# A change to a kernel

A Trainium2 kernel in raw Bass. Each change is traced through the code before it is run; then its result is given, and at the end why.

## The inputs

From the reference program:

~~~python
kernel_name = 'mk_seq_postln_d1_jaxref_r8_d94f27'
~~~

The reference program's inputs, by name, type and shape:

~~~text
L0_attn_hidden_states: float32 [1, 1024, 512]
L0_attn_in_proj_w: float32 [18560, 512]
L0_attn_conv_w: float32 [10240, 1, 4]
L0_attn_conv_b: float32 [10240]
L0_attn_dt_bias: float32 [128]
L0_attn_A_log: float32 [128]
L0_attn_D: float32 [128]
L0_attn_norm_w: float32 [8192]
L0_attn_out_proj_w: float32 [512, 8192]
L0_ffn_weight: float32 [512, 512]
L0_ffn_bias: float32 [512]
~~~

## The kernel

This version passes the check below. Parts that the changes do not touch are left out, as marked.

~~~python
from contextlib import ExitStack
import concourse.bass as bass
import concourse.mybir as mybir
import numpy as np
F32 = mybir.dt.float32
BF16 = mybir.dt.bfloat16
ALU = mybir.AluOpType
ACT = mybir.ActivationFunctionType
AX_X = mybir.AxisListType.X
P = 128
L, HID, NH, HD, G, NS, KC = 1024, 512, 128, 64, 8, 128, 4
DIN = NH * HD
NCH = L // P
KH = HID // P
UPG = DIN // G // P
HPG = NH // G
UNITS = G * UPG
# ... lines 18 to 38 left out
PROLOGUE_ITEMS = ["b", "c", "x", "cb", "bn"]
ITEMS_PER_GROUP = sum(len(bank_items(v, False, False)) for v in range(UPG))
BANK_BASE = (len(PROLOGUE_ITEMS) + sum(len(bank_items(v, True, False)) for v in range(UPG))
             - ITEMS_PER_GROUP)
EPILOGUE_ITEMS = ["a", "var"] + ["o"] * 4
def bank_count(g, v, item, first, last, nth=0):
    base = len(PROLOGUE_ITEMS) if first else ITEMS_PER_GROUP * g + BANK_BASE
    before = sum(len(bank_items(u, first, last)) for u in range(v))
    if v == UPG:
        return base + before + EPILOGUE_ITEMS.index(item) + nth + 1
    return base + before + bank_items(v, first, last).index(item) + 1
class Event:
    def __init__(self, sem, per=1, start=0):
        self.sem, self.per, self.start = sem, per, start
    def at(self, n, i=None):
        i = self.per if i is None else i + 1
        return self.per * (n - self.start) + i
def build(nc, a):
    with ExitStack() as ctx:
# ... lines 58 to 61 left out
        def sem(name):
            return ctx.enter_context(nc.semaphore(name))
# ... lines 64 to 68 left out
        raw = sb("raw", [P, 2 * HID])
        rawo = sb("rawo", [P, HID])
        ws = sb("ws", [P, 2, 2, 2, HID], BF16)
        wo = sb("wo", [P, 2, UPG, HID], BF16)
        ys = sb("ys", [P, 2, UPG, L], BF16)
        bcraw = sb("bcraw", [P, HID])
        par = sb("par", [P, 4, 8])
        bcpar = sb("bcpar", [P, 2, 5])
        xpad = sb("xpad", [P, PAD + L])
        xT = sb("xT", [P, 2, L])
# ... lines 79 to 88 left out
        xsf = sb("xsf", [P, L])
        xdf = sb("xdf", [P, L])
        xs = sb("xs", [P, 2, NCH, P], BF16)
        xd = sb("xd", [P, 2, NCH, P], BF16)
        st = sb("st", [P, NCH, P])
        sts = sb("sts", [P, 2, NCH, P], BF16)
        eb = sb("eb", [P, L])
        yt = sb("yt", [P, L])
        ssq = sb("ssq", [P, L])
        csg = sb("csg", [SELK, L], BF16)
        hp = sb("hp", [P, 4, NCH, HPG])
# ... lines 100 to 103 left out
        ones = sb("ones", [P, 1])
        eps = sb("eps", [P, 1])
        sd = sb("sd", [P, NCH])
        rstd = sb("rstd", [P, NCH])
        small = sb("small", [P, 16])
        pa = [psum("pa0", 512), psum("pa1", 512)]
        pb = psum("pb", L)
        pc = [psum("pc0", 512), psum("pc1", 512)]
        pd = psum("pd", L)
        bank_full = [sem("bank0_full"), sem("bank1_full")]
# ... lines 114 to 120 stand in the diff
        bcw_hi, bcw_split = sem("bcw_hi"), sem("bcw_split")
        conv = event("conv", 3, -1)
        x_ready = event("x_ready", 1, -1)
        bc_conv, bc_silu = sem("bc_conv"), sem("bc_silu")
        bc_hi, bc_lo = sem("bc_hi"), sem("bc_lo")
        ct_ready = sem("ct_ready")
        xtr = event("xtr")
        xs_f, xd_f = event("xs_f"), event("xd_f")
        xs_hi, xs_lo = event("xs_hi"), event("xs_lo")
        xd_hi, xd_lo = event("xd_hi"), event("xd_lo")
        pc_full = event("pc_full", 6)
        relu = event("relu", 4)
        expd = event("expd", 4)
        ebd = event("ebd", 2)
        glm, gl_hi, gl_lo = event("glm", 4), event("gl_hi", 4), event("gl_lo", 4)
        states = event("states")
        scan = event("scan", NCH - 1)
        st_hi, st_lo = event("st_hi"), event("st_lo")
        ydiag = event("ydiag", 4)
        yoff = event("yoff")
        y_off, y_diag, y_sum, y_gate = (event("y_off"), event("y_diag"), event("y_sum"),
# ... lines 142 to 152 left out
        hp_dram, cs_dram = a["hp_dram"], a["cs_dram"]
# ... lines 154 to 165 left out
        T = [acc[:].rearrange("p c n -> p (c n)")[:, i * L:(i + 1) * L] for i in range(4)]
# ... lines 167 to 193 left out
        def _(sp):
            def before():
                for dst, src in ((identf[:], a["identf"]), (identb[:], a["identb"]),
                                 (tri[:], a["tri"]), (e127, a["e127"]), (sel[:], a["sel"]),
                                 (raw[:, 0:HID], a["dt_w"]),
                                 (dtb, a["dt_bias"].unsqueeze(0).broadcast_to([P, NH])),
                                 (alog, a["A_log"].unsqueeze(0).broadcast_to([P, NH]))):
                    sp.dma_start(dst, src).then_inc(cin, 16)
                sp.dma_start(stage.rearrange("p (k t) -> p k t", k=KH),
                             a["hT"].rearrange("(k p) t -> p k t", p=P)).then_inc(cin2, 16)
                load_bc(0, 0)
            def load_bc(g, i):
                if not (isinstance(g, int) and g == 0 and i == 0):
                    sp.wait_ge(bcw_split, 2 * g + i)
                sp.dma_start(bcraw[:], bc_w[2 * g + i]).then_inc(bcraw_in, 16)
                if i == 0:
                    if not (isinstance(g, int) and g == 0):
                        sp.wait_ge(bc_conv, 6 * g)
                    sp.dma_start(bcpar[:], bc_pars[g]).then_inc(bcpar_in, 16)
            def load_group(g, first=False):
# ... lines 214 to 224 stand in the diff
                    sp.wait_ge(s_dve, 2)
                    for k in range(3):
                        if k:
                            sp.wait_ge(wsplit.sem, k)
                        sp.dma_start(raw[:], w_sets[k]).then_inc(raw_in, 16)
                        if k < 2:
                            sp.dma_start(par[:, k], pars[k]).then_inc(par_in, 16)
                        if k == 1:
                            load_bc(0, 1)
                    sp.wait_ge(s_dve, SETUP_DVE_HP)
                    sp.wait_ge(s_act, 10)
                    sp.dma_start(hp_dram.rearrange("g p k c h -> p g (k c h)"),
                                 hpx.rearrange("p g k c h -> p g (k c h)")).then_inc(s_hp, 16)
                    for i in range(SPLITS):
                        sp.dma_start(cs_dram[:, i * HPG:(i + 1) * HPG, :],
# ... lines 240 to 244 left out
                if v in (0, 3) and not last:
                    load_bc(g + 1, (0, 3).index(v))
                if not (last and v == UPG - 1):
                    sp.wait_ge(wsplit.sem, wsplit.at(n + 1))
                    sp.dma_start(raw[:], w_sets[n + 3]).then_inc(raw_in, 16)
                if not (first and v == 0):
# ... lines 251 to 256 stand in the diff
                sp.dma_start(hid, a["hidden"].rearrange("(c p) n -> p c n", p=P)).then_inc(f_in, 16)
                sp.dma_start(fw, a["ffn_w"].rearrange("(c p) n -> p c n", p=P)).then_inc(f_in, 16)
                sp.dma_start(fbias, a["ffn_bias"].unsqueeze(0).broadcast_to([P, HID])).then_inc(f_in, 16)
                for c in range(NCH):
                    sp.wait_ge(fo_ready, c + 1)
                    sp.dma_start(a["out"][c * P:(c + 1) * P, :], acc[:, c]).then_inc(f_out, 16)
                sp.wait_ge(f_out, 16 * NCH)
            walk(sp, step, before, after)
        @block.tensor
        def _(pe):
# ... lines 267 to 302 left out
            def cb_items(g, count_cb, count_bn):
                pe.wait_ge(bc_lo, 2 * g + 2)
                pe.wait_ge(bc_hi, 2 * g + 2)
                for b in range(2):
# ... lines 307 to 311 left out
                    last.then_inc(bank_full[b], 1)
                for b in range(2):
# ... lines 314 to 317 left out
                    last.then_inc(bank_full[b], 1)
            def step(g, v, prologue=False, first=False, last=False):
                n = UPG * g + v
                if prologue:
                    for i, item in enumerate("bc"):
                        pe.wait_ge(bcw_split, i + 1)
                        for b in range(2):
                            project(bank(b, i + 1), bcw[:, 0], bcw[:, 1], b).then_inc(bank_full[b], 1)
                    pe.wait_ge(wsplit.sem, wsplit.at(-1))
                    for b in range(2):
                        project(bank(b, 3), ws[:, 1, 0, 0], ws[:, 1, 1, 0], b).then_inc(bank_full[b], 1)
                    cb_items(0, 4, 5)
                    return
                def count(item):
                    return bank_count(g, v, item, first, last)
                w = ws[:, v % 2]
                def broadcast(i):
                    b, half = i % 2, i % 2
                    if v == 0 and i == 0:
                        pe.wait_ge(csg_in, 16 * (g + 1))
                    if i >= 2:
                        pe.wait_ge(relu.sem, relu.at(n, i - 2))
                    elif not (first and v == 0):
                        pe.wait_ge(ebd.sem, ebd.at(n - 1, i))
                    h = 2 * v + (i // 2)
                    if i < 4:
                        which = sel[:, h, 0:1].broadcast_to([SELK, P])
                    else:
                        which = sel[:, 2 * v:2 * v + 2].rearrange("k h d -> k (h d)")
                    pe.matmul(pc[b][:], which, csg[:, half * HALF:(half + 1) * HALF],
                              start=True, stop=True).then_inc(pc_full.sem, 1)
                def diagonal(i):
                    head, half = i // 2, i % 2
                    pe.wait_ge(gl_lo.sem, gl_lo.at(n, i))
                    if i == 0:
                        pe.wait_ge(xs_lo.sem, xs_lo.at(n))
                        pe.wait_ge(xs_hi.sem, xs_hi.at(n))
                        if not (first and v == 0):
                            pe.wait_ge(y_diag.sem, y_diag.at(n - 1))
                    r = slice(head * HD, (head + 1) * HD)
                    for c in range(4):
                        k, t = 4 * half + c, slice(c * P, (c + 1) * P)
                        m = three(pd[r, k * P:(k + 1) * P], xs[:, 0, k, r], xs[:, 1, k, r],
                                  gl[:, i, 0, t], gl[:, i, 1, t], True, True)
                    m.then_inc(ydiag.sem, 1)
                def out_tile(b):
                    if b == 0 and v in (1, 5):
                        pe.wait_ge(y_hi.sem, y_hi.at(n - 2))
                        pe.wait_ge(y_lo.sem, y_lo.at(n - 2))
                        pe.wait_ge(wo_lo.sem, wo_lo.at(n - 2))
                    if v in range(1, 5):
                        out_half(bank(b, count("o")), 2 * (v - 1) + b, 4).then_inc(bank_full[b], 1)
                    else:
                        out_half(bank(b, count("a")), 2 * ((v - 5) % UPG) + b,
# ... lines 372 to 389 stand in the diff
                for c in range(NCH):
# ... lines 391 to 399 stand in the diff
                for c in range(NCH - 1):
# ... lines 401 to 407 stand in the diff
                    diagonal(i)
                if v in (2, 4) and not last:
                    i = (2, 4).index(v)
                    pe.wait_ge(bcw_split, 2 * (g + 1) + i + 1)
                    for b in range(2):
                        project(bank(b, count("bc")), bcw[:, 0], bcw[:, 1], b).then_inc(bank_full[b], 1)
# ... lines 414 to 417 left out
            def out_half(out, tile, u0):
                t = slice(tile * P, (tile + 1) * P)
                for u in range(u0, u0 + 4):
                    m = three(out, ys[:, 0, u, t], ys[:, 1, u, t], wo[:, 0, u], wo[:, 1, u],
                              u == u0, u == u0 + 3)
                return m
            def y_from_state(g, v, m):
                pe.wait_ge(st_lo.sem, st_lo.at(m))
                pe.wait_ge(st_hi.sem, st_hi.at(m))
                if v == 1:
                    pe.wait_ge(ct_ready, g + 1)
                for c in range(1, NCH):
                    t = slice(c * P, (c + 1) * P)
                    k = three(pb[:, t], sts[:, 0, c], sts[:, 1, c], cT[:, 0, t], cT[:, 1, t],
                              True, True)
                k.then_inc(yoff.sem, 1)
            def variance(g, count):
                n = UPG * g
                pe.wait_ge(y_ssq.sem, y_ssq.at(n - 1))
                for b in range(2):
# ... lines 438 to 441 left out
                    m.then_inc(bank_full[b], 1)
            def after():
                n = UNITS
                def count(item, nth=0):
                    return bank_count(G - 1, UPG, item, False, True, nth)
                y_from_state(G, 0, n - 1)
                for b in range(2):
                    out_half(bank(b, count("a")), NCH - 2 + b, 0).then_inc(bank_full[b], 1)
# ... lines 450 to 452 left out
                pe.wait_ge(wo_lo.sem, wo_lo.at(n - 1))
                for tile in range(NCH):
                    b = tile % 2
                    out_half(bank(b, count("o", tile // 2)), tile, 4).then_inc(bank_full[b], 1)
# ... lines 457 to 479 left out
        def _(act):
            A = act.activation
            def before():
# ... lines 483 to 485 left out
                A(ws[:, 0, 0, 0], raw[:, 0:HID], ACT.Copy).then_inc(s_act, 1)
# ... lines 487 to 492 left out
                A(csp[:, 0], pb[:], ACT.Copy).then_inc(s_act, 1)
# ... lines 494 to 500 left out
            def set_hi(k, parity):
                act.wait_ge(raw_in, 16 * (k + 1))
                A(ws[:, parity, 0], raw[:].rearrange("p (a n) -> p a n", a=2),
                  ACT.Copy).then_inc(w_hi, 1)
# ... lines 505 to 507 left out
            def bc_conv_in(b, i, count, g):
                act.wait_ge(bank_full[b], count)
# ... lines 510 to 512 left out
            def bc_take(g, i, count, n, first):
                if n is not None:
                    act.wait_ge(conv.sem, conv.at(n))
# ... lines 516 to 525 left out
            def x_take(k, vk, count, b):
                if b == 0:
                    act.wait_ge(par_in, 16 * (k + 1))
                act.wait_ge(bank_full[b], count)
                A(xpad[:, PAD + b * HALF:PAD + (b + 1) * HALF], pa[b][:], ACT.Copy)
                A(xT[:, vk % 2, b * HALF:(b + 1) * HALF], pa[b][:], ACT.Identity,
                  bias=par[:, vk % 4, KC:KC + 1],
                  scale=par[:, vk % 4, KC - 1:KC]).then_inc(bank_free[b], 1)
            def wo_high(m, vm):
                act.wait_ge(rawo_in, 16 * (m + 1))
                A(wo[:, 0, vm], rawo[:], ACT.Identity, scale=par[:, vm % 4, 6:7]).then_inc(wo_hi.sem, 1)
            def keep_half(b, tile, count):
                act.wait_ge(bank_full[b], count)
                A(accg[:, tile], pa[b][:], ACT.Copy).then_inc(bank_free[b], 1)
            def bn_take(count):
                for b in range(2):
                    act.wait_ge(bank_full[b], count)
                    A(bnat[:, b].rearrange("p c n -> p (c n)"), pa[b][:].bitcast(BF16),
                      ACT.Copy).then_inc(bank_free[b], 1)
            def gate_parts(m, vm):
                act.wait_ge(y_gate.sem, y_gate.at(m))
                A(ys[:, 0, vm], yt[:], ACT.Copy).then_inc(y_hi.sem, 1)
                A(eb[:], yt[:], ACT.Square).then_inc(y_sq.sem, 1)
            def spread(g, count):
                for b in range(2):
                    act.wait_ge(bank_full[b], count)
                    A(sd[:, 4 * b:4 * b + 4], pa[b][:, 0:4], ACT.Sqrt, bias=eps[:],
                      scale=1.0 / (DIN // G)).then_inc(bank_free[b], 1)
            def step(g, v, prologue=False, first=False, last=False):
                n = UPG * g + v
                if prologue:
# ... lines 557 to 559 left out
                    act.wait_ge(bank_full[1], 1)
# ... lines 561 to 568 left out
                    act.wait_ge(conv.sem, conv.at(-1))
                    A(xT[:, 0], xT[:, 0], ACT.Silu).then_inc(x_ready.sem, 1)
                    bn_take(5)
                    return
                def count(item):
                    return bank_count(g, v, item, first, last)
                def decay(i):
                    b, head, half = i % 2, i // 2, i % 2
                    act.wait_ge(pc_full.sem, pc_full.at(n, i))
                    if i >= 2:
                        act.wait_ge(gl_lo.sem, gl_lo.at(n, i - 2))
                    elif not (first and v == 0):
                        act.wait_ge(gl_lo.sem, gl_lo.at(n - 1, i + 2))
                    for c in range(4):
                        m = A(ex[:, b, c * P:(c + 1) * P], pc[b][:, c * P:(c + 1) * P], ACT.Relu,
                              bias=hp[:, 2, 4 * half + c, 2 * v + head:2 * v + head + 1], scale=-1.0)
                    m.then_inc(relu.sem, 1)
                    act.wait_ge(relu.sem, relu.at(n, i))
                    A(ex[:, b], ex[:, b], ACT.Exp, scale=-1.0).then_inc(expd.sem, 1)
                def matrix_hi(i):
                    act.wait_ge(glm.sem, glm.at(n, i))
                    if not (first and v == 0):
                        act.wait_ge(ydiag.sem, ydiag.at(n - 1, i))
                    A(gl[:, i, 0], ex[:, i % 2], ACT.Copy).then_inc(gl_hi.sem, 1)
                x_next = not (last and v == UPG - 1)
                keep = v >= 5 or (v == 0 and not first)
                keep_tile = 2 * ((v - 5) % UPG)
# ... lines 596 to 626 stand in the diff
                    keep_half(1, keep_tile + 1, count("a"))
# ... lines 628 to 633 stand in the diff
                    act.wait_ge(conv.sem, conv.at(n))
                    A(xT[:, (v + 1) % 2], xT[:, (v + 1) % 2], ACT.Silu).then_inc(x_ready.sem, 1)
                if not (first and v == 0):
                    act.wait_ge(y_ssq.sem, y_ssq.at(n - 1))
                for b in range(2):
                    act.wait_ge(pc_full.sem, pc_full.at(n, 4 + b))
                    A(eb[:, b * HALF:(b + 1) * HALF], pc[b][:], ACT.Exp).then_inc(ebd.sem, 1)
                act.wait_ge(scan.sem, scan.at(n))
                if not (first and v == 0):
                    act.wait_ge(yoff.sem, yoff.at(n - 1))
                A(sts[:, 0, 1:].rearrange("p c n -> p (c n)"),
                  st[:, 1:].rearrange("p c n -> p (c n)"), ACT.Copy).then_inc(st_hi.sem, 1)
                if v in (2, 4) and not last:
                    bc_take(g + 1, (2, 4).index(v), count("bc"), n, False)
                if v == 0 and not first:
                    spread(g, count("var"))
                if v == UPG - 1 and not last:
                    bn_take(count("bn"))
            def after():
# ... lines 653 to 660 stand in the diff
                spread(G, count("var"))
                for c in range(2 * NCH):
                    act.wait_ge(f_var, c + 1)
                    A(small[:, 15:16], small[:, 7:8], ACT.Sqrt, bias=eps[:]).then_inc(f_sd, 1)
            walk(act, step, before, after)
        @block.vector
        def _(dve):
# ... lines 668 to 672 left out
            def before():
                dve.wait_ge(s_act, 1)
                dve.tensor_tensor(hs[:, 1].rearrange("p k t -> p (k t)"), stage,
                                  hs[:, 0].rearrange("p k t -> p (k t)"), ALU.subtract).then_inc(s_dve, 1)
                dve.wait_ge(s_act, 2)
                made[0] = 1
                chain(dve.tensor_tensor(ws[:, 0, 1, 0], raw[:, 0:HID], ws[:, 0, 0, 0], ALU.subtract))
                dve.wait_ge(s_pe, 1)
                chain(dve.tensor_tensor(chunks(T[0]), chunks(pb[:]), over_chunks(dtb), ALU.add))
# ... lines 682 to 690 left out
                chain(dve.scalar_tensor_tensor(T[1], T[1], 1.0, T[2], ALU.add, ALU.mult))
                chain(dve.tensor_scalar(T[0], T[0], 0.0, None, ALU.max))
                chain(dve.scalar_tensor_tensor(T[0], T[1], 2.0, T[0], ALU.mult, ALU.add))
                chain(dve.scalar_tensor_tensor(chunks(T[1]), chunks(T[0]), -1.0, over_chunks(alog),
                                               ALU.mult, ALU.mult))
# ... lines 696 to 702 left out
                chain(dve.tensor_tensor(T[3], pd[:], T[2], ALU.subtract))
                assert made[0] == SETUP_DVE_DIFF
                chain(dve.tensor_tensor(res1, pb[:], csp[:, 0], ALU.subtract))
                assert made[0] == SETUP_DVE_R1
                dve.wait_ge(s_act, 9)
                chain(dve.tensor_tensor(res2, res1, csp[:, 1], ALU.subtract))
                assert made[0] == SETUP_DVE_R2
                chain(dve.tensor_copy(by_group(0), chunk_group_head(T[0])))
                chain(dve.tensor_tensor(by_group(1), chunk_group_head(T[0]), chunk_group_head(T[3]),
# ... lines 712 to 728 stand in the diff
                conv_taps(bcT[:], bcpar[:, i], bc_conv, 3 * (2 * g + i))
            def cb_take(g, count):
                for b in range(2):
                    dve.wait_ge(bank_full[b], count)
                    m = dve.tensor_tensor(cbm[:, 4 * b:4 * b + 4],
                                          pa[b][:].rearrange("p (c n) -> p c n", c=4),
                                          tri[:].unsqueeze(1).broadcast_to([P, 4, P]), ALU.mult)
                    m.then_inc(bank_free[b], 1)
            def ct_take(g):
                dve.wait_ge(bc_lo, 2 * g + 2)
                dve.wait_ge(bc_hi, 2 * g + 2)
                dve.tensor_copy(cT[:].rearrange("p s t -> p (s t)"),
                                cnext[:].rearrange("p s t -> p (s t)")).then_inc(ct_ready, 1)
            def gate_diag(m, vm):
                if not (isinstance(m, int) and m == 0):
                    dve.wait_ge(y_sq.sem, y_sq.at(m - 1))
                    dve.wait_ge(y_lo.sem, y_lo.at(m - 1))
# ... lines 746 to 766 stand in the diff
                dve.tensor_tensor(yt[:], yt[:], zT[:], ALU.mult).then_inc(y_gate.sem, 1)
            def add_out(tile, b, count):
                dve.wait_ge(bank_full[b], count)
                dve.tensor_tensor(accg[:, tile], accg[:, tile], pa[b][:], ALU.add).then_inc(bank_free[b], 1)
                dve.wait_ge(bank_free[b], count)
                dve.scalar_tensor_tensor(acc[:, tile], accg[:, tile], rstd[:, tile:tile + 1],
                                         acc[:, tile], ALU.mult, ALU.add).then_inc(acc_sum, 1)
# ... lines 774 to 778 left out
            def step(g, v, prologue=False, first=False, last=False):
                n = UPG * g + v
                if prologue:
                    bc_conv_of(0, 0, 1)
                    bc_conv_of(0, 1, 2)
                    x_conv(-1, -1, 3)
                    cb_take(0, 4)
                    ct_take(0)
                    return
                def count(item):
                    return bank_count(g, v, item, first, last)
                x_next = not (last and v == UPG - 1)
                started = not (first and v == 0)
                add = v in range(1, 5) and not first
                def times(kind, dst, ev, used):
                    if started:
                        dve.wait_ge(used.sem, used.at(n - 1))
                    dve.tensor_tensor(dst[:].rearrange("p (c h d) -> p c h d", c=NCH, h=2),
                                      pb[:].rearrange("p (c h d) -> p c h d", c=NCH, h=2),
                                      hp[:, kind, :, 2 * v:2 * v + 2].unsqueeze(3)
                                      .broadcast_to([P, NCH, 2, HD]), ALU.mult).then_inc(ev.sem, 1)
                def times_hi(part, src, ready, hi, used):
                    dve.wait_ge(ready.sem, ready.at(n))
                    if started:
                        dve.wait_ge(used.sem, used.at(n - 1))
                    dve.tensor_copy(part[:, 0].rearrange("p c n -> p (c n)"), src[:]).then_inc(hi.sem, 1)
                def matrix(i):
                    dve.wait_ge(expd.sem, expd.at(n, i))
                    dve.tensor_tensor(ex[:, i % 2], ex[:, i % 2],
                                      cbm[:, 4 * (i % 2):4 * (i % 2) + 4].rearrange("p c n -> p (c n)"),
                                      ALU.mult).then_inc(glm.sem, 1)
                def matrix_lo(i):
                    dve.wait_ge(gl_hi.sem, gl_hi.at(n, i))
                    dve.tensor_tensor(gl[:, i, 1], ex[:, i % 2], gl[:, i, 0],
# ... lines 813 to 858 stand in the diff
                        m = dve.scalar_tensor_tensor(
# ... lines 860 to 865 stand in the diff
                    cb_take(g + 1, count("cb"))
            def after():
                n = UNITS
# ... lines 869 to 875 stand in the diff
                made[0] = 0
                def link(m):
                    chain(m, f_chain)
                A, B, C, D = xsf[:, 0:HID], xsf[:, HID:], xdf[:, 0:HID], xdf[:, HID:]
                X1, Y = yt[:, 0:HID], yt[:, HID:]
                def quantise(out, sem_out):
# ... lines 882 to 884 left out
                    link(dve.tensor_tensor(D, C, B, ALU.subtract))
                    dve.tensor_tensor(C, A, C, ALU.subtract)
                    dve.tensor_scalar(B, B, tie, m[0], ALU.subtract, ALU.add)
                    link(dve.tensor_scalar(D, D, tie, m[1], ALU.subtract, ALU.add))
                    dve.tensor_scalar(C, C, tie, m[2], ALU.subtract, ALU.add)
                    link(dve.tensor_scalar(D, D, m[1], None, ALU.subtract))
                    link(dve.scalar_tensor_tensor(B, B, m[0], D, ALU.subtract, ALU.add))
                    dve.scalar_tensor_tensor(out, C, m[2], B, ALU.subtract, ALU.add).then_inc(*sem_out)
                dve.wait_ge(f_in, 48)
                for o in range(4):
# ... lines 895 to 904 left out
                    dve.tensor_tensor(w, b3, scale.unsqueeze(2).broadcast_to([P, 4, P]),
                                      ALU.mult).then_inc(fw_quant, 1)
                    dve.wait_ge(fw_quant, o + 1)
                for k in range(KH):
                    dve.wait_ge(fw_tr, k + 1)
                    src = pc[k % 2][:]
# ... lines 911 to 926 left out
                for c in range(NCH):
                    if c == 0:
                        dve.wait_ge(acc_sum, NCH * G)
                    else:
                        dve.wait_ge(fo_ready, c)
                    link(dve.tensor_tensor(Y, hid[:, c], acc[:, c], ALU.add))
# ... lines 933 to 935 left out
                    link(dve.tensor_scalar(scale, amax, 3.0, 1.0 / 6.0, ALU.min, ALU.mult))
                    dve.reciprocal(inv, scale)
                    link(dve.tensor_scalar(A, X1, -3.0, 3.0, ALU.max, ALU.min))
                    link(dve.tensor_scalar(A, A, inv, None, ALU.mult))
                    quantise(fq, (fq_ready, 1))
                    link(dve.tensor_tensor(Y, X1, fbias, ALU.add))
                    dve.wait_ge(fq_tr, c + 1)
                    dve.tensor_copy(fqt.rearrange("p k t -> p (k t)"),
                                    pb[:, 0:256].bitcast(BF16)).then_inc(fqt_ready, 1)
                    dve.wait_ge(f_mm, c + 1)
                    link(dve.scalar_tensor_tensor(Y, pd[:, 0:HID], scale, Y, ALU.mult, ALU.add))
                    norm(acc[:, c], Y, 2 * c + 1, fo_ready)
            walk(dve, step, before, after)
        @block.gpsimd
        def _(pool):
            def before():
# ... lines 952 to 960 stand in the diff
                pool.wait_ge(bcw_hi, 2 * g + i + 1)
                pool.tensor_tensor(bcw[:, 1], bcraw[:], bcw[:, 0], ALU.subtract).then_inc(bcw_split, 1)
            def bc_low(g, i):
# ... lines 964 to 969 stand in the diff
            def gate_sum(m, vm):
                pool.wait_ge(y_sq.sem, y_sq.at(m))
                if vm == 0:
                    pool.tensor_tensor(ssq[:], eb[:], ones[:].broadcast_to([P, L]),
                                       ALU.mult).then_inc(y_ssq.sem, 1)
                else:
                    pool.wait_ge(y_ssq.sem, y_ssq.at(m - 1))
                    pool.tensor_tensor(ssq[:], ssq[:], eb[:], ALU.add).then_inc(y_ssq.sem, 1)
            def step(g, v, prologue=False, first=False, last=False):
# ... lines 979 to 1009 stand in the diff
def kernel(L0_attn_hidden_states, L0_attn_in_proj_w, L0_attn_conv_w, L0_attn_conv_b, L0_attn_dt_bias,
           L0_attn_A_log, L0_attn_D, L0_attn_norm_w, L0_attn_out_proj_w, L0_ffn_weight, L0_ffn_bias):
    import concourse.bacc as bacc
    from concourse.bass_utils import run_bass_kernel_spmd
    import ml_dtypes
# ... lines 1015 to 1017 left out
    tiles = w.reshape(-1, P, KH, P).transpose(0, 3, 2, 1).reshape(-1, P, HID)
    z_t, x_t, b_t, c_t = 0, UNITS, 2 * UNITS, 2 * UNITS + G
    wo = np.ascontiguousarray(np.asarray(L0_attn_out_proj_w).T).reshape(UNITS, P, HID)
    sets = np.zeros((UNITS + 2, P, 2, HID), f32)
    sets[:UNITS, :, 0] = tiles[x_t:x_t + UNITS]
    sets[1:UNITS + 1, :, 1] = tiles[z_t:z_t + UNITS]
    bc_w = np.stack([tiles[b_t:b_t + G], tiles[c_t:c_t + G]], axis=1).reshape(2 * G, P, HID)
    taps = np.concatenate([np.asarray(L0_attn_conv_w)[:, 0, :],
                           np.asarray(L0_attn_conv_b)[:, None]], axis=1).reshape(-1, P, KC + 1)
    pars = np.zeros((UNITS, P, 8), f32)
    pars[:, :, 0:KC + 1] = taps[:UNITS]
    pars[:, :, 5] = np.repeat(np.asarray(L0_attn_D), HD).reshape(UNITS, P)
    pars[:, :, 6] = np.asarray(L0_attn_norm_w).reshape(UNITS, P)
# ... lines 1031 to 1045 left out
    aps = {k: nc.dram_tensor("in_" + k, x.shape, mybir.dt.from_np(x.dtype), kind="ExternalInput").ap()
           for k, x in ins.items()}
    aps["out"] = nc.dram_tensor("out", (L, HID), F32, kind="ExternalOutput").ap()
    aps["hp_dram"] = nc.dram_tensor("hp_dram", (G, P, 4, NCH, HPG), F32, kind="Internal").ap()
    aps["cs_dram"] = nc.dram_tensor("cs_dram", (G, SELK, L), BF16, kind="Internal").ap()
# ... lines 1051 to 1053 left out
~~~

## The check

Each version is built for the chip and then run in the instruction-level simulator with its race detector on. The run must end, and the outputs must be finite and agree with the reference within bounds. A version can fail by a data race, a semaphore race, a deadlock, NaN or inf, wrong values, a read of memory that it has not written, or a refusal by the build. The simulator fills memory that was never written with NaN and refuses most reads of bytes that still belong to an earlier tile.

## Change 1, to the kernel above

~~~diff
--- before.py
+++ after.py
@@ -114,7 +114,7 @@
         bank_free = [sem("bank0_free"), sem("bank1_free")]
         raw_in, rawo_in, par_in = sem("raw_in"), sem("rawo_in"), sem("par_in")
         bcraw_in, bcpar_in = sem("bcraw_in"), sem("bcpar_in")
-        csg_in, hp_in = sem("csg_in"), sem("hp_in")
+        csg_in, hp_in, hpc_in = sem("csg_in"), sem("hp_in"), sem("hpc_in")
         w_hi = sem("w_hi")
         wsplit = event("wsplit", 1, -1)
         wo_hi, wo_lo = event("wo_hi"), event("wo_lo")
@@ -214,11 +214,14 @@
                 if first:
                     sp.wait_ge(s_hp, 16 * 4)
                 else:
-                    n = UPG * g - 1
-                    sp.wait_ge(pc_full.sem, pc_full.at(n))
-                    sp.wait_ge(scan.sem, scan.at(n))
+                    sp.wait_ge(pc_full.sem, pc_full.at(UPG * g - 1))
                 sp.dma_start(csg[:], cs_dram[g]).then_inc(csg_in, 16)
-                sp.dma_start(hp[:], hp_dram[g]).then_inc(hp_in, 16)
+                if not first:
+                    sp.wait_ge(gl_lo.sem, gl_lo.at(UPG * g - 1))
+                sp.dma_start(hp[:, 0:3], hp_dram[g, :, 0:3]).then_inc(hp_in, 16)
+                if not first:
+                    sp.wait_ge(scan.sem, scan.at(UPG * g - 1))
+                sp.dma_start(hp[:, 3], hp_dram[g, :, 3]).then_inc(hpc_in, 16)
             def step(g, v, prologue=False, first=False, last=False):
                 n = UPG * g + v
                 if prologue:
@@ -251,6 +254,7 @@
                     sp.wait_ge(wo_lo.sem, wo_lo.at(n - 1))
                 sp.dma_start(rawo[:], wo_w[n]).then_inc(rawo_in, 16)
                 if not (last and v >= UPG - 2):
+                    sp.wait_ge(conv.sem, conv.at(n, 0))
                     sp.dma_start(par[:, (v + 2) % 4], pars[n + 2]).then_inc(par_in, 16)
             def after():
                 sp.wait_ge(bank_full[1], bank_count(G - 1, UPG - 1, "z", False, True))
@@ -372,18 +376,19 @@
                                  0).then_inc(bank_full[b], 1)
                 def project_z(b):
                     project(bank(b, count("z")), w[:, 0, 1], w[:, 1, 1], b).then_inc(bank_full[b], 1)
-                broadcast(0)
-                broadcast(1)
+                early = v in (0, 1, 3, 5)
+                if early:
+                    broadcast(0)
+                    broadcast(1)
                 pe.wait_ge(wsplit.sem, wsplit.at(n))
                 for b in range(2):
                     if not (last and v == UPG - 1):
                         project(bank(b, count("x")), w[:, 0, 0], w[:, 1, 0], b).then_inc(bank_full[b], 1)
-                    broadcast(2 + b)
-                if not (first and v == 0):
-                    y_from_state(g, v, n - 1)
-                out = v >= 5 or not first
-                if out:
-                    out_tile(0)
+                    if b or not early:
+                        broadcast(2 * b)
+                        broadcast(2 * b + 1)
+                    if b == 0 and not (first and v == 0):
+                        y_from_state(g, v, n - 1)
                 pe.wait_ge(x_ready.sem, x_ready.at(n - 1))
                 if not (first and v == 0):
                     pe.wait_ge(y_off.sem, y_off.at(n - 1))
@@ -391,9 +396,11 @@
                     m = pe.transpose(pb[:, c * P:(c + 1) * P], xT[:, v % 2, c * P:(c + 1) * P],
                                      identf[:])
                 m.then_inc(xtr.sem, 1)
-                if out:
+                if v >= 5 or not first:
+                    out_tile(0)
                     out_tile(1)
                 project_z(0)
+                project_z(1)
                 pe.wait_ge(xs_f.sem, xs_f.at(n))
                 pe.wait_ge(xd_lo.sem, xd_lo.at(n))
                 pe.wait_ge(xd_hi.sem, xd_hi.at(n))
@@ -401,7 +408,6 @@
                     m = three(pb[:, c * P:(c + 1) * P], bnat[:, 0, c], bnat[:, 1, c],
                               xd[:, 0, c], xd[:, 1, c], True, True)
                 m.then_inc(states.sem, 1)
-                project_z(1)
                 broadcast(4)
                 broadcast(5)
                 for i in range(4):
@@ -596,31 +602,27 @@
                 if v == 0:
                     act.wait_ge(hp_in, 16 * (g + 1))
                 decay(0)
-                decay(1)
                 if x_next:
-                    set_hi(n + 2, (v + 1) % 2)
                     act.wait_ge(conv.sem, conv.at(n - 1))
                     if v in (3, 5) and not last:
                         act.wait_ge(bc_conv, 3 * (2 * (g + 1) + (3, 5).index(v) + 1))
                     if not (first and v == 0):
                         act.wait_ge(y_diag.sem, y_diag.at(n - 1))
                     x_take(n + 1, v + 1, count("x"), 0)
+                decay(1)
                 matrix_hi(0)
-                matrix_hi(1)
                 if x_next:
                     x_take(n + 1, v + 1, count("x"), 1)
-                if not (first and v == 0):
-                    act.wait_ge(ydiag.sem, ydiag.at(n - 1))
-                    wo_high(n - 1, (v - 1) % UPG)
+                matrix_hi(1)
                 if v in (2, 4) and not last:
                     act.wait_ge(ct_ready, g + 1)
                     bcw_take(g + 1, (2, 4).index(v))
-                decay(2)
+                if not (first and v == 0):
+                    gate_parts(n - 1, (v - 1) % UPG)
                 if keep:
                     keep_half(0, keep_tile, count("a"))
+                decay(2)
                 decay(3)
-                if not (first and v == 0):
-                    gate_parts(n - 1, (v - 1) % UPG)
                 matrix_hi(2)
                 matrix_hi(3)
                 if keep:
@@ -628,6 +630,7 @@
                 for b in range(2):
                     act.wait_ge(bank_full[b], count("z"))
                     A(zT[:, b * HALF:(b + 1) * HALF], pa[b][:], ACT.Silu).then_inc(bank_free[b], 1)
+                wo_high(n, v)
                 if v in (3, 5) and not last:
                     bc_finish(g + 1, (3, 5).index(v))
                 if x_next:
@@ -653,8 +656,6 @@
                 n = UNITS
                 def count(item, nth=0):
                     return bank_count(G - 1, UPG, item, False, True, nth)
-                act.wait_ge(ydiag.sem, ydiag.at(n - 1))
-                wo_high(n - 1, UPG - 1)
                 for b in range(2):
                     keep_half(b, NCH - 2 + b, count("a"))
                 gate_parts(n - 1, UPG - 1)
@@ -712,17 +713,20 @@
                                         ALU.mult))
                 chain(dve.tensor_copy(by_group(2), chunk_group_head(T[2])))
                 assert made[0] == SETUP_DVE_HP
-            def conv_taps(dst, taps, ev_sem, base):
+            def conv_taps(dst, taps, ev_sem, base, between=()):
                 for j in range(PAD):
                     i = PAD - 1 - j
                     dve.scalar_tensor_tensor(dst, xpad[:, i:i + L], taps[:, i:i + 1], dst, ALU.mult,
                                              ALU.add).then_inc(ev_sem, 1)
+                    if j < len(between):
+                        between[j]()
                     if j < PAD - 1:
                         dve.wait_ge(ev_sem, base + j + 1)
-            def x_conv(n, v, count):
+            def x_conv(n, v, count, between=()):
                 for b in range(2):
                     dve.wait_ge(bank_free[b], count)
-                conv_taps(xT[:, (v + 1) % 2], par[:, (v + 1) % 4], conv.sem, conv.at(n - 1))
+                conv_taps(xT[:, (v + 1) % 2], par[:, (v + 1) % 4], conv.sem, conv.at(n - 1),
+                          between)
             def bc_conv_of(g, i, count):
                 for b in range(2):
                     dve.wait_ge(bank_free[b], count)
@@ -746,21 +750,19 @@
                 dve.wait_ge(ydiag.sem, ydiag.at(m))
                 dve.scalar_tensor_tensor(yt[:], xT[:, vm % 2], par[:, vm % 4, 5:6], pd[:], ALU.mult,
                                          ALU.add).then_inc(y_diag.sem, 1)
+            def wo_low(m, vm):
+                dve.wait_ge(wo_hi.sem, wo_hi.at(m))
+                dve.scalar_tensor_tensor(wo[:, 1, vm], rawo[:], par[:, vm % 4, 6:7],
+                                         wo[:, 0, vm], ALU.mult, ALU.subtract).then_inc(wo_lo.sem, 1)
+            def decay_off(m):
+                dve.wait_ge(yoff.sem, yoff.at(m))
+                dve.wait_ge(ebd.sem, ebd.at(m))
+                dve.tensor_tensor(eb[:, P:], pb[:, P:], eb[:, P:], ALU.mult).then_inc(y_off.sem, 1)
             def state_lo(m):
                 dve.wait_ge(st_hi.sem, st_hi.at(m))
                 dve.tensor_tensor(sts[:, 1, 1:], st[:, 1:], sts[:, 0, 1:],
                                   ALU.subtract).then_inc(st_lo.sem, 1)
-            def wo_low(m, vm):
-                dve.wait_ge(wo_hi.sem, wo_hi.at(m))
-                dve.scalar_tensor_tensor(wo[:, 1, vm], rawo[:], par[:, vm % 4, 6:7],
-                                         wo[:, 0, vm], ALU.mult, ALU.subtract).then_inc(wo_lo.sem, 1)
-            def gate(m, vm, z_count):
-                dve.wait_ge(yoff.sem, yoff.at(m))
-                dve.wait_ge(ebd.sem, ebd.at(m))
-                dve.tensor_tensor(eb[:, P:], pb[:, P:], eb[:, P:], ALU.mult).then_inc(y_off.sem, 1)
-                dve.wait_ge(y_off.sem, y_off.at(m))
-                dve.wait_ge(y_diag.sem, y_diag.at(m))
-                dve.tensor_tensor(yt[:, P:], yt[:, P:], eb[:, P:], ALU.add).then_inc(y_sum.sem, 1)
+            def gate(m, z_count):
                 dve.wait_ge(y_sum.sem, y_sum.at(m))
                 for b in range(2):
                     dve.wait_ge(bank_free[b], z_count)
@@ -813,46 +815,45 @@
                                       ALU.subtract).then_inc(gl_lo.sem, 1)
                 if started:
                     gate_diag(n - 1, (v - 1) % UPG)
-                    state_lo(n - 1)
                 if v == 0:
                     for b in range(2):
                         dve.wait_ge(bank_free[b], len(PROLOGUE_ITEMS) - 1 if first else
                                     bank_count(g - 1, UPG - 1, "cb", False, False))
+                if started:
+                    state_lo(n - 1)
+                    wo_low(n - 1, (v - 1) % UPG)
+                if v in (3, 5) and not last:
+                    bc_conv_of(g + 1, (3, 5).index(v), bank_count(g, v - 1, "bc", first, last))
+                if started:
+                    decay_off(n - 1)
                 matrix(0)
                 matrix(1)
-                if v in (3, 5) and not last:
-                    bc_conv_of(g + 1, (3, 5).index(v), bank_count(g, v - 1, "bc", first, last))
                 matrix_lo(0)
-                matrix_lo(1)
                 if started:
-                    wo_low(n - 1, (v - 1) % UPG)
-                    gate(n - 1, (v - 1) % UPG,
-                         bank_count(g - 1, UPG - 1, "z", False, False) if v == 0 else
+                    gate(n - 1, bank_count(g - 1, UPG - 1, "z", False, False) if v == 0 else
                          bank_count(g, v - 1, "z", first, last))
-                if add:
-                    add_out(2 * (v - 1), 0, count("o"))
                 if v == 0:
                     dve.wait_ge(hp_in, 16 * (g + 1))
                 dve.wait_ge(xtr.sem, xtr.at(n))
                 times(1, xdf, xd_f, xd_lo)
+                times_hi(xd, xdf, xd_f, xd_hi, states)
+                matrix_lo(1)
+                if add:
+                    add_out(2 * (v - 1), 0, count("o"))
                 times(0, xsf, xs_f, xs_lo)
-                times_hi(xd, xdf, xd_f, xd_hi, states)
+                times_hi(xs, xsf, xs_f, xs_hi, ydiag)
                 matrix(2)
-                times_hi(xs, xsf, xs_f, xs_hi, ydiag)
                 matrix(3)
                 if add:
                     add_out(2 * (v - 1) + 1, 1, count("o"))
-                matrix_lo(2)
-                if x_next:
-                    x_conv(n, v, count("x"))
-                matrix_lo(3)
-                if v == 0 and started:
-                    ct_take(g)
-                dve.wait_ge(states.sem, states.at(n))
-                if started:
-                    dve.wait_ge(st_hi.sem, st_hi.at(n - 1))
-                dve.tensor_copy(st[:, 1], pb[:, 0:P]).then_inc(scan.sem, 1)
-                for c in range(1, NCH - 1):
+                def scan_start():
+                    if v == 0:
+                        dve.wait_ge(hpc_in, 16 * (g + 1))
+                    dve.wait_ge(states.sem, states.at(n))
+                    if started:
+                        dve.wait_ge(st_lo.sem, st_lo.at(n - 1))
+                    dve.tensor_copy(st[:, 1], pb[:, 0:P]).then_inc(scan.sem, 1)
+                def scan_next(c):
                     dve.wait_ge(scan.sem, scan.at(n, c - 1))
                     for h in range(2):
                         r = slice(h * HD, (h + 1) * HD)
@@ -860,6 +861,17 @@
                             st[:, c + 1, r], st[:, c, r], hp[:, 3, c, 2 * v + h:2 * v + h + 1],
                             pb[:, c * P + h * HD:c * P + (h + 1) * HD], ALU.mult, ALU.add)
                     m.then_inc(scan.sem, 1)
+                if x_next:
+                    x_conv(n, v, count("x"), (lambda: matrix_lo(2), lambda: matrix_lo(3),
+                                              scan_start))
+                else:
+                    matrix_lo(2)
+                    matrix_lo(3)
+                    scan_start()
+                if v == 0 and started:
+                    ct_take(g)
+                for c in range(1, NCH - 1):
+                    scan_next(c)
                 if v == 0 and not first:
                     rstd_take(g, count("var"))
                 if v == UPG - 1 and not last:
@@ -869,7 +881,8 @@
                 gate_diag(n - 1, UPG - 1)
                 state_lo(n - 1)
                 wo_low(n - 1, UPG - 1)
-                gate(n - 1, UPG - 1, bank_count(G - 1, UPG - 1, "z", False, True))
+                decay_off(n - 1)
+                gate(n - 1, bank_count(G - 1, UPG - 1, "z", False, True))
                 rstd_take(G, bank_count(G - 1, UPG, "var", False, True))
                 for tile in range(NCH):
                     add_out(tile, tile % 2, bank_count(G - 1, UPG, "o", False, True, tile // 2))
@@ -952,9 +965,13 @@
                 pool.memset(xpad[:, 0:PAD], 0.0).then_inc(s_pool, 1)
                 pool.memset(eps[:], EPS).then_inc(s_pool, 1)
                 pool.memset(ones[:], 1.0).then_inc(s_pool, 1)
-            def split_set(k, parity):
+            def split_set(k, parity, hi_too=True):
+                src = raw[:].rearrange("p (a n) -> p a n", a=2)
+                if hi_too:
+                    pool.wait_ge(raw_in, 16 * (k + 1))
+                    pool.tensor_tensor(ws[:, parity, 0], src, ones[:].unsqueeze(2)
+                                       .broadcast_to([P, 2, HID]), ALU.mult).then_inc(w_hi, 1)
                 pool.wait_ge(w_hi, k + 1)
-                src = raw[:].rearrange("p (a n) -> p a n", a=2)
                 pool.tensor_tensor(ws[:, parity, 1], src, ws[:, parity, 0],
                                    ALU.subtract).then_inc(wsplit.sem, 1)
             def split_bc(g, i):
@@ -964,6 +981,10 @@
                 pool.wait_ge(bc_hi, 2 * g + i + 1)
                 pool.tensor_tensor((bT, cnext)[i][:, 1], bcT[:], (bT, cnext)[i][:, 0],
                                    ALU.subtract).then_inc(bc_lo, 1)
+            def add_off(m):
+                pool.wait_ge(y_off.sem, y_off.at(m))
+                pool.wait_ge(y_diag.sem, y_diag.at(m))
+                pool.tensor_tensor(yt[:, P:], yt[:, P:], eb[:, P:], ALU.add).then_inc(y_sum.sem, 1)
             def gate_low(m, vm):
                 pool.wait_ge(y_hi.sem, y_hi.at(m))
                 pool.tensor_tensor(ys[:, 1, vm], yt[:], ys[:, 0, vm], ALU.subtract).then_inc(y_lo.sem, 1)
@@ -979,31 +1000,36 @@
                 n = UPG * g + v
                 if prologue:
                     split_bc(0, 0)
-                    split_set(0, 1)
+                    split_set(0, 1, False)
                     split_bc(0, 1)
-                    split_set(1, 0)
+                    split_set(1, 0, False)
                     bc_low(0, 0)
                     bc_low(0, 1)
                     pool.wait_ge(s_dve, SETUP_DVE_HP)
                     pool.wait_ge(s_act, 10)
                     pool.memset(acc[:], 0.0).then_inc(s_pool, 1)
                     return
+                if not (first and v == 0):
+                    add_off(n - 1)
                 if not (last and v == UPG - 1):
+                    if first and v == 0:
+                        pool.wait_ge(bank_full[1], len(PROLOGUE_ITEMS))
                     split_set(n + 2, (v + 1) % 2)
                 if v in (2, 4) and not last:
                     split_bc(g + 1, (2, 4).index(v))
-                if not (first and v == 0):
-                    gate_low(n - 1, (v - 1) % UPG)
                 for part, f, hi, lo in ((xd, xdf, xd_hi, xd_lo), (xs, xsf, xs_hi, xs_lo)):
                     pool.wait_ge(hi.sem, hi.at(n))
                     pool.tensor_tensor(part[:, 1].rearrange("p c n -> p (c n)"), f[:],
                                        part[:, 0].rearrange("p c n -> p (c n)"),
                                        ALU.subtract).then_inc(lo.sem, 1)
+                    if f is xdf and not (first and v == 0):
+                        gate_low(n - 1, (v - 1) % UPG)
                 if not (first and v == 0):
                     gate_sum(n - 1, (v - 1) % UPG)
                 if v in (3, 5) and not last:
                     bc_low(g + 1, (3, 5).index(v))
             def after():
+                add_off(UNITS - 1)
                 gate_low(UNITS - 1, UPG - 1)
                 gate_sum(UNITS - 1, UPG - 1)
             walk(pool, step, before, after)
~~~

### Trace

1. Hunks in order:
 - New semaphore `hpc_in`.
 - SP `load_group`: the `hp` load becomes `hp[:, 0:3]` (hp_in) and `hp[:, 3]` (hpc_in), behind gl_lo and scan waits. The par load gains `conv.at(n, 0)`.
 - PE: broadcasts reordered by `early`, y_from_state between x0 and x1, out tiles after the transposes, both z projections before states.
 - ACT: set_hi dropped from the step, gate_parts earlier, `wo_high(n, v)` in step n, and gone from `after`.
 - DVE: `between` callbacks in the conv, gate split into decay_off and gate, scan_start waits st_lo, reordered body.
 - Pool: writes the high weights itself, add_off, gate_low moved.

2. hp split. Here UPG = 8192/8/128 = 8. Kinds 0 and 1 are read by `times`, kind 2 by ACT `decay`, kind 3 by the scan. For g=1 SP waits gl_lo.at(7), all four. gl_lo(7,3) follows expd(7,3), hence relu(7,3), the last kind-2 read. On DVE it follows the waits on xd_f and xs_f, so both `times` are complete. Kind 3 waits scan.at(7); the scan gives 1 + 6 = 7 increments, matching per = NCH-1. Readers wait hp_in 16(g+1) in ACT and DVE, and `hpc_in` 16(g+1) in scan_start at v==0. Each semaphore has one DMA in flight. The shapes [P,3,8,16] and [P,8,16] agree on both sides. Closed.

3. par. conv.at(n,0) = 3(n+1)+1, and x_conv(n) starts from 3n+3, so its first tap meets it. For n=2, slot 0 receives pars[4]; the old pars[0] was read by wo_low(0) and gate_diag(0) in DVE step 1, and by wo_high(0) in ACT step 0, before wo_hi. All precede conv(2). x_conv(n) needs par n+1, loaded in step n-1, so no cycle forms. The last group stops at v=5, and x_conv runs through v=6.

4. Weights. Set n+2 goes to parity (v+1)%2, which held set n, read by PE in step n-1. Set_hi left ACT; what orders Pool's write? `add_off(n - 1)` waits y_diag(n-1), which follows ydiag(n-1), issued after both z projections of step n-1; the Trainium skill's TensorE page says matmuls complete in program order. For n=0, set 2 overwrites parity 1, read by the prologue's x projection (item 3), and `bank_full[1]` at 5 covers it. raw_in 16(k+1)=48 covers the data.
 w_hi receives 1 and 2 from the prologue and 3 onward from Pool, which has already waited for 2. The multiply by `ones` ([P,1]→[P,1,1]→[P,2,512]) is SBUF-only and legal on Pool, and the subtract waits w_hi first. `ones` is a Pool memset; Pool's later bcw_split feeds PE, whose bank_full it waits, so the memset is complete. raw n+3 still waits wsplit.

5. wo_high one step earlier. Could wo[:,0,v] be overwritten while PE reads it? Units 0..3 are read at v=5,6,7 and the next v=0; units 4..7 at v=1..4. The tight cases are v=0 writing unit 0 and v=4 writing unit 4. ACT has waited `bank_full[b]` for z on both banks, and z now follows both out tiles on PE. Closed. rawo[n] is loaded after wo_lo(n-1), early in DVE step n, and wo_hi(n-1) was made in ACT step n-1, so no cycle. In step 0, ACT has passed hp_in, which implies s_hp 64, so saved setup data is in DRAM even if buffers were shared.

6. Bank counts. Each bank still sees x, then a or o, then z, then the rest; only the other PE work between these fills moved.

7. Deadlock, middle trip (v=2, not early). PE: x0, B0, B1, y_from_state, x1, B2, B3. DVE gate_diag, state_lo, wo_low use step n-1 results; st_lo releases y_from_state, yoff releases decay_off. ACT: decay0, x_take0 (after y_diag), decay1, so relu 0 and 1 release B2 and B3. y_off releases the transposes. DVE matrix0, matrix1, lo0 need expd and gl_hi(0), present. gate needs y_sum from Pool, whose add_off is first in its step. xtr then allows times1, the xd high part and lo1. ACT gate_parts gets y_gate, decay2 gets gl_lo(0), decay3 gets gl_lo(1). z0 needs add_out0; z1 needs add_out1, after matrix3, after decay3. No edge returns to a blocked PE.

8. Deadlock, v=5,6,7,0. z1 needs keep_half(1), which follows matrix_hi(3), which needs glm(3); DVE reaches matrix(3) without states. keep_half(0) needs out_tile(0), after B3, which only needs relu(1), already past. At v=3,5 x_take0 waits for bc_conv, issued before decay_off and needing only the previous step's bc bank. In the conv, lo2 and lo3 need gl_hi(2), gl_hi(3); scan_start is the third callback (PAD=3), after the last conv increment. The last step calls all three directly.

9. pb, yt, eb. y_from_state writes pb after st_lo(n-1), hence after the scan. Transposes wait y_off; states wait xs_f and xd_lo, so both `times` reads are over. Pool's add_off waits y_off and y_diag, and gate waits y_sum. gate_parts squares into eb only after y_gate, hence after add_off's read. The next eb write waits y_ssq(n-1). gate_diag waits y_sq and y_lo before rewriting yt. zT is rewritten after y_gate(n-1).

10. st: scan_start waits st_lo(n-1), which itself follows st_hi(n-1), so both readers are done. PE diagonals wait y_diag(n-1) for pd. The xs high copy waits for all of ydiag(n-1).

11. Tail. `after` on Pool has add_off(63) before gate_low; DVE runs decay_off then gate; wo_high(63) is in the last step. SP loads hid, fw and fbias after the last z on bank 1, which now precedes states. The lines naming their storage are left out; z on bank 1 is still the last projection, so weight or input storage is safe. Any other overlap cannot be settled here.

12. Weighing. The riskiest new access is Pool's write of ws[:, parity, 0], closed by y_diag(n-1) inside add_off and by bank_full[1] at 5 on the first trip. Next comes wo_high in step n, closed by the z waits. The residual doubt is the unseen storage of the final loads. The forecast is a pass.

Verdict before the run: it passes the check (chance of passing: 85 in 100).

### Result

The version passed the check.

## Why change 1 passed

A near version failed with a semaphore race:

~~~text
SemaphoreRace: SP (I-95) increments semaphore 106:par_in from 48 to 64 and is not ordered after Activation (I-6280)'s wait for it >= 48, which can be met by SP (I-90) (incremented it to 48) and also by this update: on hardware the wait may pass after either.
~~~

From that version to this one:

~~~diff
--- before.py
+++ after.py
@@ -255,4 +255,5 @@
                 sp.dma_start(rawo[:], wo_w[n]).then_inc(rawo_in, 16)
                 if not (last and v >= UPG - 2):
+                    sp.wait_ge(conv.sem, conv.at(n, 0))
                     sp.dma_start(par[:, (v + 2) % 4], pars[n + 2]).then_inc(par_in, 16)
             def after():
~~~

The riskiest line is the `par` load on SP. In step n, ACT's `x_take` waits `par_in` for 16(n+2), and the load of `pars[n+2]` raises it to 16(n+3).

Before the change, for n of 1 and above, SP's wait on `wo_lo.at(n - 1)` also ordered this: `wo_high(n - 1, ...)` ran on ACT in step n, after `x_take`. The change moves it to `wo_high(n, v)`, so `wo_lo.at(n - 1)` now shows only that ACT finished the `x_take` of step n-1.

The near version lacks `sp.wait_ge(conv.sem, conv.at(n, 0))`. Its message names 48 to 64 against ACT's wait for >= 48. By the printed counts these are the load of `pars[3]` in step 1 and the wait with k = 2.

With the line, SP waits at n=1 for conv 3·2+1 = 7. That is the first tap of `x_conv`, issued after its waits on both `bank_free`, which ACT raises in `x_take` after the `par_in` wait. So the increment is ordered after the wait.

The deciding rule is the message's: a later increment that could also meet a wait must be ordered after it, or after the increments that the wait counted. The Trainium skill's DMA page gives a related hazard, two DMAs in flight sharing one semaphore. Whether the near version would read stale parameters on a chip is not run.

The trace in hindsight. The forecast was right, but the trace closed the main risk only in part; Step 3 counted conv.at(n,0) as 3(n+1)+1 and used it for reuse of the `par` slots and for absence of a cycle. It never set ACT's `par_in` wait against the next increment, nor tied the new line to the moved `wo_high`. Step 5 saw that move but checked only `wo` and `rawo`. Step 2 did weigh DMAs in flight, for the `hp` semaphores alone. Step 6 rested on the left-out `bank_items`. Step 11 left open the storage of the final loads; the pass settles that for the simulator only.

To carry over. When a consumer's instruction moves to an earlier step, list every wait elsewhere that used its completion. For each DMA semaphore there, check that the next increment is still ordered after the wait for the previous count, or after the increments which that wait counted.
